# A change to a kernel

A Trainium2 kernel in raw Bass. Each change is traced through the code before it is run; then its result is given, and at the end why.

## The inputs

From the reference program:

~~~python
kernel_name = 'mk_vit_tower_d1_tok_img512_r4_83a207'
~~~

The reference program's inputs, by name, type and shape:

~~~text
x: float32 [64, 3, 112, 112]
L0_tok_W_patch: float32 [768, 128]
L0_tok_b_patch: float32 [128]
L0_tok_pos_embed: float32 [1, 49, 128]
L0_tok_W_coord: float32 [128, 8]
L0_tok_b_coord: float32 [8]
L0_tok_W_spinor: float32 [128, 4]
L0_tok_b_spinor: float32 [4]
L0_tok_W_embed: float32 [8, 128]
L0_tok_b_embed: float32 [128]
L0_tok_ln_gamma: float32 [128]
L0_tok_ln_beta: float32 [128]
L0_tok_W_out: float32 [128, 128]
L0_tok_b_out: float32 [128]
L0_attn_Lambda_re: float32 [128, 64]
L0_attn_Lambda_im: float32 [128, 64]
L0_attn_P: float32 [128, 64, 2]
L0_attn_B: float32 [128, 64, 2]
L0_attn_C: float32 [128, 64, 2]
L0_attn_D: float32 [128]
L0_attn_log_step: float32 [128]
L0_ffn_gate_w: float32 [8, 128]
L0_ffn_gate_b: float32 [8]
L0_ffn_sw1: float32 [2, 512, 128]
L0_ffn_sb1: float32 [2, 512]
L0_ffn_sw2: float32 [2, 128, 512]
L0_ffn_sb2: float32 [2, 128]
L0_ffn_rw1: float32 [8, 512, 128]
L0_ffn_rb1: float32 [8, 512]
L0_ffn_rw2: float32 [8, 128, 512]
L0_ffn_rb2: float32 [8, 128]
~~~

## The kernel

This version passes the check below. Parts that the changes do not touch are left out, as marked.

~~~python
from contextlib import ExitStack
import concourse.bass as bass
from concourse import mybir
F32 = mybir.dt.float32
F32R = mybir.dt.float32r
F16 = mybir.dt.float16
BF16 = mybir.dt.bfloat16
I32 = mybir.dt.int32
U32 = mybir.dt.uint32
ALU = mybir.AluOpType
ACT = mybir.ActivationFunctionType
AX = mybir.AxisListType
B, C, IMG, P = 64, 3, 112, 16
NH = IMG // P
L = NH * NH
D = 128
DC, DS = 8, 4
N = 64
F = 512
FO = F // 128
NS, E = 2, 8
NX = NS + E
T = B * L
PAIR = 2 * L
NPAIR = B // 2
GP = 4
GT = GP * PAIR
NG = T // GT
TILES = 4
# ... lines 30 to 34 left out
CH = HP // TILES
CONV_H = 16
CONVS = D // CONV_H
HB = 4
HALF = HB // 2
W_OUT = 3
W_CONV = 12
W_END = 17
LN_EPS = 1e-5
KIND = 8
BLK = 256
NB = (2 * T + E * (BLK - 1)) // BLK
SLOTS = NB * BLK
# ... lines 48 to 61 stand in the diff
NV = V_B1 + NX * FO
def tower(nc, x, W_patch, b_patch, pos_embed, W_coord, b_coord, W_spinor, b_spinor, W_embed, b_embed,
# ... lines 64 to 66 left out
    with ctx:
        base = (nc.sbuf_base + 31) // 32 * 32
        end = {}
        def place(name, shape, region, dt=F32):
            size = 2 if dt in (F16, BF16) else 4
            for n in shape[1:]:
                size *= n
            at = end[region]
            end[region] = (at + size + 31) // 32 * 32
            return nc.alloc_sbuf_tensor_at(name, shape, dt, offset=at)
        def region(name, start, size):
            end[name] = start
            return start + size
# ... lines 80 to 86 stand in the diff
        base_h = at
        at = region("h", at, SH)
# ... lines 89 to 114 left out
        Wp = place("Wp", [128, KT, D], "a")
        wout = place("wout", [D, D], "a")
# ... lines 117 to 140 stand in the diff
        hot = [place(f"hot{i}", [PAIR, NPAIR, E], "y") for i in range(2)]
        red = place("red", [PAIR, NPAIR], "y")
# ... lines 143 to 172 left out
        mv2 = place("mv2", [PAIR, NPAIR, 2], "y")
        rs2 = place("rs2", [PAIR, NPAIR], "y")
# ... lines 175 to 183 stand in the diff
        Vr = place("Vr", [128, HP, KIND], "b1")
# ... lines 185 to 196 left out
        assert end["b1"] <= end["b"] - SB_ // 2, (end["b1"], end["b"])
        raw1 = place("raw1", [128, NX * FO, D], "st")
# ... lines 199 to 206 stand in the diff
        assert end["g"] <= base_h, (end["g"], base_h)
        h = place("h", [PAIR, NPAIR, D], "h")
# ... lines 209 to 213 left out
        ident = place("ident", [128, 128], "k")
# ... lines 215 to 219 left out
        vcol = place("vcol", [D, NV], "k")
# ... lines 221 to 240 left out
        ksb = place("ksb", [L, D], "k")
# ... lines 242 to 263 stand in the diff
        bias_ready = sem("bias_ready")
        b_ready, sq_ready, rec_ready, q_ready = (sem(n) for n in ("b_ready", "sq_ready", "rec_ready", "q_ready"))
        cauchy_done, kf_ready, kf_T, kk_ready, at_ready, k_T, k_ready = (sem(n) for n in (
            "cauchy_done", "kf_ready", "kf_T", "kk_ready", "at_ready", "k_T", "k_ready"))
        tp_done = [sem(f"tp_done{i}") for i in range(2)]
        tp_copied = [sem(f"tp_copied{i}") for i in range(2)]
        x_sorted = [sem(f"x_sorted{c}") for c in range(C)]
        proj_done, xT_ready, a_done, mani_read, xtok_ready, xtok_used, xn_ready = (
            [sem(f"{n}{i}") for i in range(2)] for n in
            ("proj_done", "xT_ready", "a_done", "mani_read", "xtok_ready", "xtok_used", "xn_ready"))
        xnT_done, xnT_ready, wout_done, h_ready, u_ready = (
            [sem(f"{n}{i}") for i in range(2)] for n in
            ("xnT_done", "xnT_ready", "wout_done", "h_ready", "u_ready"))
# ... lines 277 to 319 stand in the diff
            return v.unsqueeze(0)
        def over_l(v, k):
            return v[:, bass.ds(CH * k, CH)].unsqueeze(2).broadcast_to([128, CH, L])
        def cauchy_b(engine, ops, k):
            ops.tensor_tensor(bT[:, :, :], over_l(s2, k), tan2[:, :].unsqueeze(1).broadcast_to([128, CH, L]), ALU.mult)
            engine.drain()
            ops.tensor_tensor(bT[:, :, :], bT[:, :, :], over_l(par[:, 7, :], k), ALU.subtract).then_inc(b_ready, 1)
        def conv_weights(i):
            return W_CONV + i * (W_END - W_CONV) // CONVS
# ... lines 329 to 333 left out
        def _(sp_):
# ... lines 335 to 378 left out
            sp_.wait_ge(cauchy_done, TILES)
            zero_block(1, 0, HB, ld_zero)
            sp_.wait_ge(k_ready, 1)
            sp_.dma_start(kpad[:, 0:L, :].rearrange("b l d -> l b d"), ksb[:, :].rearrange("l (b d) -> l b d", b=HB)).then_inc(st_k, 16)
            sp_.wait_ge(st_k, 16)
            for block in range(HALF, HB):
                toeplitz(block)
# ... lines 386 to 410 stand in the diff
                        sp_.wait_ge(scattered[i], 16 * TILES_OF * (NB // 2))
                if c >= 2:
                    sp_.wait_ge(out_ready, c - 1)
                for k in range(2):
                    part = rd[T * k + GT * c:T * k + GT * (c + 1), :].rearrange("(p i) d -> i p d", p=GP)
                    sp_.dma_start(rk[c % 2][:, k, :, :], part).then_inc(ld_r[c % 2], 16)
            def store(c):
                sp_.wait_ge(out_ready, c + 1)
                dst_ = out.rearrange("b l d -> (b l) d")[GT * c:GT * (c + 1), :].rearrange("(p i) d -> i p d", p=GP)
                sp_.dma_start(dst_, osb[c % 2][:, :, :]).then_inc(st_out[c % 2], 16)
# ... lines 421 to 427 stand in the diff
                load_routed(c)
            for c in range(NG):
# ... lines 430 to 435 left out
        def _(pool):
# ... lines 437 to 466 left out
            for k in range(TILES + 1):
                if k < TILES:
# ... lines 469 to 472 left out
                    for b in range(2):
                        part, cols, turn = slice(64 * b, 64 * b + 64), slice(KIND * b, KIND * (b + 1)), slice(CH * k, CH * (k + 1))
# ... lines 475 to 512 left out
            def gather(i):
                if i >= AHEAD:
                    pool.wait_ge(tin_done, i - AHEAD + 1)
                for t in range(TILES_OF):
                    at = TILES_OF * i + t
                    G.indirect_dma_start(out=xg[i % AHEAD][:, t, :], out_offset=None, in_=yd[:, :],
                                         in_offset=bass.IndirectOffsetOnAxis(ap=take[:, at:at + 1], axis=0)).then_inc(gathered[i % AHEAD], 16)
            def scatter(i):
                pool.wait_ge(og_ready, i + 1)
                for t in range(TILES_OF):
                    at = TILES_OF * i + t
# ... lines 524 to 531 stand in the diff
                if i + AHEAD < NB:
                    gather(i + AHEAD)
                scatter(i)
        @block.scalar
        def _(act):
            act.dma_start(ident[:, :], c_ident).then_inc(ld_par, 16)
# ... lines 538 to 554 left out
            def back(k, half):
                act.wait_ge(xnT_done[half], k + 1)
                nc.scalar.activation(xnT[half][:, :], bank[7 - half][:, 0:GT], ACT.Identity, scale=vcol[:, V_GAMMA:V_GAMMA + 1],
                                     bias=vcol[:, V_BETA:V_BETA + 1]).then_inc(xnT_ready[half], 1)
# ... lines 559 to 561 left out
            def conv_input(k, half):
                act.wait_ge(rstd_ready[1], k + 1)
                for g in range(GP):
                    n = GP * half + g
                    last = nc.scalar.activation(u[:, 2 * GP * k + n, :], h[:, 2 * GP * k + n, :], ACT.Identity,
                                                scale=rstd[1][:, n:n + 1], bias=shift[:, n:n + 1])
# ... lines 568 to 597 left out
            nc.scalar.activation(s2[:, :], bank[4][:, 0:HP], ACT.Exp, scale=-1.0).then_inc(s2_ready, 1)
# ... lines 599 to 601 left out
            tile(TILES - 1, False, False)
# ... lines 603 to 609 stand in the diff
                back(TILES - 1, half)
# ... lines 611 to 613 left out
            nc.scalar.copy(ksb[:, :], bank[3][0:L, 384:512]).then_inc(k_ready, 1)
# ... lines 615 to 619 left out
            for i in range(CONVS):
# ... lines 621 to 623 left out
                nc.scalar.copy(cv[i % 2][:, :].rearrange("p (s t) -> p s t", s=4),
                               bank[3 + 4 * (i % 2)][:, 0:4 * PAIR].rearrange("p (s t) -> p s t", s=4)[:, :, ::-1]).then_inc(conv_copied, 1)
# ... lines 626 to 638 stand in the diff
                    act.wait_ge(gate_done, c - 1)
# ... lines 640 to 673 stand in the diff
                    act.wait_ge(out_ready, c - 1)
                for g in range(GP):
                    p = GP * c + g
# ... lines 677 to 710 stand in the diff
        def _(dve):
            V = nc.vector
            dve.wait_ge(ld_par, 16 * 7)
            V.tensor_copy(lsrep[:, :, :], lsraw[:, :].unsqueeze(2).broadcast_to([HP, 2, N])).then_inc(lsrep_ready, 1)
# ... lines 715 to 784 left out
            def at_roots():
# ... lines 786 to 796 left out
                tt(10, t[0], t[1], ALU.subtract)
                V.tensor_tensor(t[11], t[2], t[3], ALU.add).then_inc(at_ready, 1)
# ... lines 799 to 810 stand in the diff
                    first_norm(k - 1)
                    cauchy_r(k)
# ... lines 813 to 857 left out
            V.tensor_tensor(blo[:, :, :], brow[:, :, :], bhi[:, :, :].bitcast(F32), ALU.subtract).then_inc(bias_ready, 1)
# ... lines 859 to 861 left out
            with dve.Fori(1, TILES - 1) as k:
                tile(k, False, True)
# ... lines 864 to 869 stand in the diff
                n = GP + g
                p = 2 * GP * (TILES - 1) + n
                last = V.tensor_scalar(u[:, p, :], h[:, p, :], mv[1][:, n, 0:1], rstd[1][:, n:n + 1], ALU.subtract, ALU.mult)
            last.then_inc(u_ready[1], 1)
            low_weights(4, W_CONV)
            for i in range(CONVS):
                low_weights(conv_weights(i), conv_weights(i + 1))
                dve.wait_ge(conv_T, i + 1)
                part = h[:, :, conv_channel(i):conv_channel(i) + CONV_H]
                V.tensor_tensor(part, part, bank[4 + i % 3][0:PAIR, :].rearrange("p (c g) -> p g c", c=CONV_H),
                                ALU.add).then_inc(conv_read, 1)
            dve.drain()
            def second_stats(c):
                for g in range(GP):
                    V.bn_stats(st2[:, GP * c + g, :], h[:, GP * c + g, :])
                dve.drain()
                for g in range(GP):
                    last = V.bn_aggr(mv2[:, GP * c + g, :], st2[:, GP * c + g, :])
                last.then_inc(stats2, 1)
# ... lines 889 to 906 stand in the diff
                V.tensor_tensor(part, part, bank[5][0:PAIR, :].rearrange("p (g d) -> p g d", g=GP), ALU.add).then_inc(h_added, 1)
            def wide(v):
                return v[:, :].unsqueeze(2).broadcast_to([PAIR, NPAIR, E])
            def gate_logits():
                dve.wait_ge(gate_done, NG)
# ... lines 912 to 943 left out
            def sort_places():
# ... lines 945 to 984 left out
                V.tensor_copy(rh[:, :], posi[:, :])
# ... lines 986 to 993 stand in the diff
                V.tensor_tensor(Am[b][:, :, :], rowof[:, 0:NQ, :], qh[:, js].unsqueeze(1).broadcast_to([PAIR, NQ, JG]), ALU.is_equal)
                dve.drain()
                ids = idh[:, JG * (g % 2):JG * (g % 2 + 1)]
                V.tensor_tensor(Av[b][:, :, :], Am[b][:, :, :], ids.unsqueeze(1).broadcast_to([PAIR, NQ, JG]), ALU.mult).then_inc(hot_ready, 1)
            def slot_tokens():
                dve.wait_ge(inv_T, NJ // JG)
                V.tensor_copy(inv[:, :, :], bank[6][:, 0:2 * NQ].rearrange("p (k q) -> p k q", k=2))
                dve.drain()
                V.tensor_tensor(who[:, :], inv[:, 0, :], inv[:, 1, :], ALU.add)
                V.tensor_scalar(inv[:, 1, :], inv[:, 1, :], 0.0, float(T), ALU.not_equal, ALU.mult)
                dve.drain()
                V.tensor_scalar(flag[:, :], who[:, :], 0.0, None, ALU.is_gt)
                V.scalar_tensor_tensor(inv[:, 0, :], who[:, :], 0.0, dump[:, :], ALU.is_equal, ALU.mult)
                dve.drain()
                V.scalar_tensor_tensor(srcf[:, :], who[:, :], float(T // 2), flag[:, :], ALU.add, ALU.subtract)
                V.tensor_tensor(inv[:, 0, :], inv[:, 0, :], inv[:, 1, :], ALU.add)
# ... lines 1010 to 1023 stand in the diff
                    p = GP * c + g
                    V.scalar_tensor_tensor(h[:, p, :], rk[c % 2][:, 1, g, :], cwk[1][:, p:p + 1], h[:, p, :], ALU.mult, ALU.add)
                dve.drain()
                dve.wait_ge(scl_ready, c + 1)
# ... lines 1028 to 1072 stand in the diff
        def _(pe):
            MM, TP = nc.tensor.matmul, nc.tensor.transpose
            def to_columns(dst, src):
                rows_ = src.shape[0]
                return TP(dst, src, ident[0:rows_, 0:rows_])
# ... lines 1078 to 1184 left out
                tile(k, False)
            def transpose_weights(lo, hi):
                for i in range(lo, hi):
                    if i >= 3:
                        pe.wait_ge(w_lo, i - 2)
                    for o in range(FO):
                        src = raw1[:, i * FO + o, :] if i < NX else raw2[:, i - NX, o * 128:(o + 1) * 128]
                        last = to_columns(bank[i % 3][:, o * 128:(o + 1) * 128], src)
                    last.then_inc(w_T, 1)
            def convolve(i):
                block, at = divmod(conv_channel(i), D // HB)
# ... lines 1196 to 1230 left out
            for half in range(2):
                pe.wait_ge(u_ready[half], TILES)
                pe.wait_ge(h_ready[half], TILES)
                pe.wait_ge(xnT_ready[half], TILES)
# ... lines 1235 to 1238 left out
                    transpose_conv(i - 1)
# ... lines 1240 to 1252 stand in the diff
                for g in range(GP):
                    p = GP * c + g
                    last = MM(bank[7][0:PAIR, p * E:(p + 1) * E], y32[c % 2][:, g * PAIR:(g + 1) * PAIR], gwT[:, :], start=True, stop=True)
                last.then_inc(gate_done, 1)
            def three(dst_, hi_w, lo_w, hi_x, lo_x, start, stop):
# ... lines 1258 to 1295 stand in the diff
                if c >= 1:
                    pe.wait_ge(h_added, c)
                for g in range(GP):
                    last = TP(bank[5][0:PAIR, g * D:(g + 1) * D], acc[:, g * PAIR:(g + 1) * PAIR], ident[:, :])
                last.then_inc(sum_T, 1)
# ... lines 1301 to 1306 left out
            def invert(g):
                pe.wait_ge(hot_ready, g + 1)
                b, k = g % 2, g // 2
                for j in range(JG):
                    last = MM(bank[6][:, NQ * k:NQ * (k + 1)], Bm[b][:, :, j], Av[b][:, :, j],
                              start=b == 0 and j == 0, stop=b == 1 and j == JG - 1)
                last.then_inc(inv_T, 1)
            def transpose_in(i):
                pe.wait_ge(gathered[i % AHEAD], 16 * TILES_OF * (i // AHEAD + 1))
# ... lines 1316 to 1365 stand in the diff
        "L0_attn_P", "L0_attn_B", "L0_attn_C", "L0_attn_D", "L0_attn_log_step", "L0_ffn_gate_w",
        "L0_ffn_gate_b", "L0_ffn_sw1", "L0_ffn_sb1", "L0_ffn_sw2", "L0_ffn_sb2", "L0_ffn_rw1",
        "L0_ffn_rb1", "L0_ffn_rw2", "L0_ffn_rb2"]
def kernel(**inputs):
# ... lines 1370 to 1387 left out
    for name, a in arrays.items():
        args.append(nc.dram_tensor(name, a.shape, _mybir.dt.from_np(a.dtype), kind="ExternalInput").ap())
    args.append(nc.dram_tensor("out", (B, L, D), _mybir.dt.float32, kind="ExternalOutput").ap())
# ... lines 1391 to 1393 left out
~~~

## The check

Each version is built for the chip and then run in the instruction-level simulator with its race detector on. The run must end, and the outputs must be finite and agree with the reference within bounds. A version can fail by a data race, a semaphore race, a deadlock, NaN or inf, wrong values, a read of memory that it has not written, or a refusal by the build. The simulator fills memory that was never written with NaN and refuses most reads of bytes that still belong to an earlier tile.

## Change 1, to the kernel above

~~~diff
--- before.py
+++ after.py
@@ -48,14 +48,22 @@
 TILES_OF = BLK // 128
 NQ = SLOTS // 128
 NSH = NG * NS
-NU = NSH + NB
-RA = FO + 2 * F
-RB = 2 + 2 * FO * D
+RA = FO + F
+RB = FO * D + D
 NJ = NPAIR * 2
 JG = 16
 NCNT = (T + BLK - 1) // BLK
-S_EXP = 8
 AHEAD = 4
+LEAD = 12
+EVERY = 6
+ORDER = list(range(LEAD))
+for _i in range(NB):
+    ORDER.append(NSH + _i)
+    if _i % EVERY == EVERY - 1 and LEAD + _i // EVERY < NSH:
+        ORDER.append(LEAD + _i // EVERY)
+AT = {n: q for q, n in enumerate(ORDER)}
+NU = len(ORDER)
+S_EXP = 4
 V_BPATCH, V_GAMMA, V_BETA, V_RB2 = 0, 1, 2, 3
 V_SB2 = V_RB2 + E
 V_B1 = V_SB2 + NS
@@ -80,7 +88,7 @@
         def sem(name):
             return ctx.enter_context(nc.semaphore(name))
         at = base
-        SA, SB_, SC, SH = 2 * NS * F * 8 + E * (RA + RB) * 4, PAIR * D * 4, 2 * NX * F * 4, NPAIR * D * 4
+        SA, SB_, SC, SH = 2 * NX * F * 8, PAIR * D * 4, 2 * NX * F * 4, NPAIR * D * 4
         region("w", at, SA); at = region("a", at, SA)
         region("y", at, SB_); region("b1", at, 0); at = region("b", at, SB_)
         region("su", at, SC); region("cv", at, 0); region("st", at, SC); at = region("g", at, SC)
@@ -117,24 +125,18 @@
         wce = place("wce", [D, D], "a")
         assert end["a"] <= base + SA, (end["a"] - base, SA)
         ws1 = place("ws1", [D, NS, 2, F], "w", F32R)
-        region("wb", end["w"], 0)
         sta = place("sta", [128, E, RA], "w")
-        region("wb_end", end["w"], 0)
-        ws2 = place("ws2", [128, NS, 2, FO * D], "w", F32R)
+        ws2 = place("ws2", [128, NS, FO * D], "w")
         stb = place("stb", [128, E, RB], "w")
-        assert end["w"] <= base + SA, (end["w"], base + SA)
-        wba = [place(f"wba{i}", [128, RA], "wb", F32R) for i in range(2)]
-        wbb = [place(f"wbb{i}", [128, RB], "wb", F32R) for i in range(2)]
-        Bm = [place(f"Bm{i}", [PAIR, 128, JG], "wb", F16) for i in range(2)]
-        Am = [place(f"Am{i}", [PAIR, NQ, JG], "wb", F16) for i in range(2)]
-        Av = [place(f"Av{i}", [PAIR, NQ, JG], "wb", F16) for i in range(2)]
-        assert end["wb"] <= end["wb_end"], (end["wb"], end["wb_end"])
+        wba = [place(f"wba{i}", [128, RA], "w") for i in range(2)]
+        wbb = [place(f"wbb{i}", [128, RB], "w") for i in range(2)]
+        rbb = place("rbb", [128, E, D], "w")
+        assert end["w"] <= base + SA, (end["w"] - base, SA)
         Tt = place("Tt", [PAIR, HB, PAIR, D // HB], "b")
         region("rk", end["y"], 0)
         yh = place("yh", [D, T], "y", F32R)
         yl = place("yl", [D, T], "y", F32R)
         rk_end = end["y"]
-        ym = [place(f"ym{i}", [PAIR, GP, D], "y") for i in range(2)]
         y32 = [place(f"y32{i}", [D, GT], "y") for i in range(2)]
         acc = place("acc", [D, GT], "y")
         lg, pr, eq, rank = (place(n, [PAIR, NPAIR, E], "y") for n in ("lg", "pr", "eq", "rank"))
@@ -175,9 +177,7 @@
         sf2 = place("sf2", [PAIR, NPAIR], "y")
         assert end["y"] <= end["b"], (end["y"], end["b"])
         xg = [place(f"xg{i}", [128, TILES_OF, D], "x") for i in range(AHEAD)]
-        xh = [place(f"xh{i}", [D, BLK], "x", F32R) for i in range(2)]
-        xl = [place(f"xl{i}", [D, BLK], "x", F32R) for i in range(2)]
-        of = [place(f"of{i}", [D, BLK], "x") for i in range(2)]
+        x32 = [place(f"x32{i}", [D, BLK], "x") for i in range(2)]
         og = [place(f"og{i}", [128, TILES_OF, D], "x") for i in range(2)]
         rowof = place("rowof", [PAIR, 128, JG], "x", F16)
         assert end["x"] <= end["u"] + SH, (end["x"], end["u"])
@@ -199,8 +199,10 @@
         raw2 = place("raw2", [D, NX, F], "st")
         cv = [place(f"cv{i}", [128, 4 * PAIR], "cv") for i in range(2)]
         gf = [place(f"gf{i}", [128, FO, GT], "g") for i in range(2)]
-        gh = [place(f"gh{i}", [128, FO, GT], "g", F32R) for i in range(2)]
-        gl = [place(f"gl{i}", [128, FO, GT], "g", F32R) for i in range(2)]
+        Bm = [place(f"Bm{i}", [PAIR, 128, JG], "g", F16) for i in range(2)]
+        Am = [place(f"Am{i}", [PAIR, NQ, JG], "g", F16) for i in range(2)]
+        Av = [place(f"Av{i}", [PAIR, NQ, JG], "g", F16) for i in range(2)]
+        ym = [place(f"ym{i}", [PAIR, GP, D], "g") for i in range(4)]
         first = place("first", [PAIR, E, NPAIR], "g")
         more = place("more", [PAIR, E, NCNT], "g")
         owner = place("owner", [1, NB, E], "g")
@@ -242,22 +244,21 @@
         rev = place("rev", [PAIR, E], "k")
         assert end["k"] <= nc.sbuf_usable_end, (end["k"], nc.sbuf_usable_end)
         kpad = nc.dram_tensor("kpad", [HB, 2 * L, D // HB], F32).ap()
-        wda = nc.dram_tensor("wda", [E, 128, RA], F32).ap()
-        wdb = nc.dram_tensor("wdb", [E, 128, RB], F32).ap()
         yd = nc.dram_tensor("yd", [T, D], F32).ap()
         rd = nc.dram_tensor("rd", [2 * T + SLOTS, D], F32).ap()
         bank = [ctx.enter_context(nc.psum_tensor(f"bank{i}", [128, 512], F32)) for i in range(8)]
         ld_par, ld_tok, ld_vec, ld_wp = sem("ld_par"), sem("ld_tok"), sem("ld_vec"), sem("ld_wp")
         ld_x = [sem(f"ld_x{c}") for c in range(C)]
         ld_raw, ld_skip, ld_zero, ld_zero0 = sem("ld_raw"), sem("ld_skip"), sem("ld_zero"), sem("ld_zero0")
+        ld_rbb = sem("ld_rbb")
         ld_toep = [sem(f"ld_toep{i}") for i in range(HB)]
         ld_wa = [sem(f"ld_wa{i}") for i in range(2)]
         ld_wb = [sem(f"ld_wb{i}") for i in range(2)]
         gathered = [sem(f"gathered{i}") for i in range(AHEAD)]
         scattered = [sem(f"scattered{i}") for i in range(2)]
         ld_r = [sem(f"ld_r{i}") for i in range(2)]
-        st_zero, st_k, st_w, st_out = sem("st_zero"), sem("st_k"), sem("st_w"), [sem(f"st_out{i}") for i in range(2)]
-        st_y = [sem(f"st_y{i}") for i in range(2)]
+        st_zero, st_k, st_out = sem("st_zero"), sem("st_k"), [sem(f"st_out{i}") for i in range(2)]
+        st_y = [sem(f"st_y{i}") for i in range(4)]
         lsrep_ready, par_T, ls_T, vec_T = sem("lsrep_ready"), sem("par_T"), sem("ls_T"), sem("vec_T")
         wcT_ready, wce_T, tok_const, s2_ready = sem("wcT_ready"), sem("wce_T"), sem("tok_const"), sem("s2_ready")
         zero_ready, coef_ready, pool_const = sem("zero_ready"), sem("coef_ready"), sem("pool_const")
@@ -277,43 +278,36 @@
         stats_ready, rstd_ready = ([sem(f"{n}{i}") for i in range(2)] for n in ("stats_ready", "rstd_ready"))
         w_T, w_hi, w_lo = sem("w_T"), sem("w_hi"), sem("w_lo")
         conv_done, conv_copied, conv_T, conv_read = sem("conv_done"), sem("conv_copied"), sem("conv_T"), sem("conv_read")
-        stats2, rstd2, y_ready, y_T, yh_ready, yl_ready = (sem(n) for n in ("stats2", "rstd2", "y_ready", "y_T", "yh_ready", "yl_ready"))
+        stats2, rstd2, y_T, yh_ready, yl_ready = (sem(n) for n in ("stats2", "rstd2", "y_T", "yh_ready", "yl_ready"))
+        y_ready = [sem(f"y_ready{i}") for i in range(2)]
         gate_done, lg_ready, exp_ready, sel_ready, rank_T = (sem(n) for n in (
             "gate_done", "lg_ready", "exp_ready", "sel_ready", "rank_T"))
         sort_const, sort_tables, own_ready, hot_ready, inv_T, idx_ready = (sem(n) for n in (
             "sort_const", "sort_tables", "own_ready", "hot_ready", "inv_T", "idx_ready"))
         up_done, act_done, split_done, down_done = sem("up_done"), sem("act_done"), sem("split_done"), sem("down_done")
         acc_ready, sum_T, h_added = sem("acc_ready"), sem("sum_T"), sem("h_added")
-        tin_done, xh_ready, xl_ready, of_ready, tout_done, og_ready = (sem(n) for n in (
-            "tin_done", "xh_ready", "xl_ready", "of_ready", "tout_done", "og_ready"))
+        tin_done, x_ready, og_ready = (sem(n) for n in ("tin_done", "x_ready", "og_ready"))
         scl_ready, out_ready = sem("scl_ready"), sem("out_ready")
         block = ctx.enter_context(nc.Block())
-        def weights(i, part):
+        def weights(i):
+            if i < NS:
+                return ws1[:, i, 0, :]
             if i < NX:
-                return ws1[:, i, part, :] if i < NS else sta[:, i - NS, FO + F * part:FO + F * (part + 1)].bitcast(F32R)
-            i -= NX
-            return ws2[:, i, part, :] if i < NS else stb[:, i - NS, 2 + F * part:2 + F * (part + 1)].bitcast(F32R)
-        def unit(n):
-            if n < NSH:
-                c, e = n // NS, n % NS
-                return GT, yh[:, GT * c:GT * (c + 1)], yl[:, GT * c:GT * (c + 1)]
-            i = n - NSH
-            return BLK, xh[i % 2][:, :], xl[i % 2][:, :]
-        def up_weights(n, o, part):
-            at = o * 128 + F * part
-            if n < NSH:
-                return ws1[:, n % NS, part, o * 128:(o + 1) * 128]
-            return wba[(n - NSH) % 2][:, FO + at:FO + at + 128]
-        def down_weights(n, o, part):
-            at = o * D + F * part
-            if n < NSH:
-                return ws2[:, n % NS, part, o * D:(o + 1) * D]
-            return wbb[(n - NSH) % 2][:, 2 + at:2 + at + D]
-        def up_bias(n, o):
+                return sta[:, i - NS, FO:FO + F]
+            if i < NX + NS:
+                return ws2[:, i - NX, :]
+            return stb[:, i - NX - NS, 0:FO * D]
+        def shared_at(q):
+            return 0 <= q < NU and ORDER[q] < NSH
+        def routed_at(q):
+            return 0 <= q < NU and ORDER[q] >= NSH
+        def width(q):
+            return GT if ORDER[q] < NSH else BLK
+        def bias1(n, o):
             if n < NSH:
                 at = V_B1 + FO * (n % NS) + o
                 return vcol[:, at:at + 1]
-            return wba[(n - NSH) % 2][:, o:o + 1].bitcast(F32)
+            return wba[(n - NSH) % 2][:, o:o + 1]
         def tokens(c):
             return bass.ds(GT * c, GT)
         def rows(v):
@@ -386,25 +380,21 @@
             zero_block(0, 0, HALF, ld_zero0)
             for block in range(HALF):
                 toeplitz(block)
-            for e in range(E):
-                sp_.wait_ge(w_lo, NS + e + 1)
-                sp_.dma_start(wda[e], sta[:, e, :]).then_inc(st_w, 16)
-            for e in range(E):
-                sp_.wait_ge(w_lo, NX + NS + e + 1)
-                sp_.dma_start(wdb[e], stb[:, e, :]).then_inc(st_w, 16)
+            for half in range(2):
+                sp_.wait_ge(proj_done[half], TILES)
+            sp_.dma_start(rbb[:, :, :], rb2.unsqueeze(0).broadcast_to([128, E, D])).then_inc(ld_rbb, 16)
             def store_y(c):
-                sp_.wait_ge(y_ready, c + 1)
+                sp_.wait_ge(y_ready[c % 2], c // 2 + 1)
                 dst_ = yd[GT * c:GT * (c + 1), :].rearrange("(p i) d -> i p d", p=GP)
-                sp_.dma_start(dst_, ym[c % 2][:, :, :]).then_inc(st_y[c % 2], 16)
+                sp_.dma_start(dst_, ym[c % 4][:, :, :]).then_inc(st_y[c % 4], 16)
             def load_weights(i):
-                n = NSH + i
                 e = sp_.value_load(ownint[0:1, i:i + 1], min_val=0, max_val=E - 1)
                 if i >= 2:
-                    sp_.wait_ge(act_done, FO * (n - 1))
-                sp_.dma_start(wba[i % 2][:, :].bitcast(F32), wda[bass.ds(e, 1)].rearrange("e p f -> (e p) f")).then_inc(ld_wa[i % 2], 16)
+                    sp_.wait_ge(act_done, FO * (AT[NSH + i - 2] + 1))
+                sp_.dma_start(wba[i % 2][:, :], sta[:, bass.ds(e, 1), :].rearrange("p e f -> p (e f)")).then_inc(ld_wa[i % 2], 16)
                 if i >= 2:
-                    sp_.wait_ge(of_ready, i - 1)
-                sp_.dma_start(wbb[i % 2][:, :].bitcast(F32), wdb[bass.ds(e, 1)].rearrange("e p f -> (e p) f")).then_inc(ld_wb[i % 2], 16)
+                    sp_.wait_ge(og_ready, i - 1)
+                sp_.dma_start(wbb[i % 2][:, :], stb[:, bass.ds(e, 1), :].rearrange("p e f -> p (e f)")).then_inc(ld_wb[i % 2], 16)
             def load_routed(c):
                 if c == 0:
                     for i in range(2):
@@ -421,7 +411,7 @@
             for c in range(NG):
                 store_y(c)
             sp_.wait_ge(own_ready, 1)
-            sp_.wait_ge(st_w, 16 * 2 * E)
+            sp_.wait_ge(w_lo, 2 * NX)
             for i in range(NB):
                 load_weights(i)
             for c in range(2):
@@ -524,8 +514,8 @@
                     G.indirect_dma_start(out=rd[:, :], out_offset=bass.IndirectOffsetOnAxis(ap=give[:, at:at + 1], axis=0),
                                          in_=og[i % 2][:, t, :], in_offset=None).then_inc(scattered[i % 2], 16)
             pool.wait_ge(idx_ready, 1)
-            for i in range(2):
-                pool.wait_ge(st_y[i], 16 * NG // 2)
+            for i in range(4):
+                pool.wait_ge(st_y[i], 16 * NG // 4)
             for i in range(AHEAD):
                 gather(i)
             for i in range(NB):
@@ -603,7 +593,7 @@
             def high_weights(lo, hi):
                 for i in range(lo, hi):
                     act.wait_ge(w_T, i + 1)
-                    nc.scalar.copy(weights(i, 0), bank[i % 3][:, :]).then_inc(w_hi, 1)
+                    nc.scalar.copy(weights(i), bank[i % 3][:, :]).then_inc(w_hi, 1)
             keep_sums(TILES - 1)
             high_weights(0, W_OUT)
             for half in range(2):
@@ -626,13 +616,13 @@
                 high_weights(conv_weights(i), conv_weights(i + 1))
             def norm(c):
                 act.wait_ge(rstd2, c + 1)
-                if c >= 2:
-                    act.wait_ge(y_T, c - 1)
-                    act.wait_ge(st_y[c % 2], 16 * (c // 2))
+                if c >= 4:
+                    act.wait_ge(y_T, c - 3)
+                    act.wait_ge(st_y[c % 4], 16 * (c // 4))
                 for g in range(GP):
                     p = GP * c + g
-                    last = nc.scalar.activation(ym[c % 2][:, g, :], h[:, p, :], ACT.Identity, scale=rs2[:, p:p + 1], bias=sf2[:, p:p + 1])
-                last.then_inc(y_ready, 1)
+                    last = nc.scalar.activation(ym[c % 4][:, g, :], h[:, p, :], ACT.Identity, scale=rs2[:, p:p + 1], bias=sf2[:, p:p + 1])
+                last.then_inc(y_ready[c % 2], 1)
             def high_y(c):
                 act.wait_ge(y_T, c + 1)
                 if c >= 2:
@@ -640,34 +630,18 @@
                     act.wait_ge(yl_ready, c - 1)
                 nc.scalar.copy(y32[c % 2][:, :], bank[6][:, 0:GT])
                 nc.scalar.copy(yh[:, tokens(c)], bank[6][:, 0:GT]).then_inc(yh_ready, 1)
-            def gelu(n):
-                width, _, _ = unit(n)
+            def gelu(q):
+                n = ORDER[q]
                 for o in range(FO):
-                    act.wait_ge(up_done, FO * n + o + 1)
-                    if o == 0 and n >= 2:
-                        act.wait_ge(split_done, 2 * (n - 1))
-                    last = nc.scalar.activation(gf[n % 2][:, o, 0:width], bank[o][:, 0:width], ACT.Gelu, bias=up_bias(n, o))
-                    if o == FO - 1:
-                        if n >= 2:
-                            act.wait_ge(down_done, n - 1)
-                        last = nc.scalar.activation(gh[n % 2][:, o, 0:width], bank[o][:, 0:width], ACT.Gelu, bias=up_bias(n, o))
-                    last.then_inc(act_done, 1)
+                    act.wait_ge(up_done, FO * q + o + 1)
+                    if o == 0 and q >= 2:
+                        act.wait_ge(down_done, q - 1)
+                    nc.scalar.activation(gf[q % 2][:, o, 0:width(q)], bank[o][:, 0:width(q)], ACT.Gelu, bias=bias1(n, o)).then_inc(act_done, 1)
             def total(c):
-                act.wait_ge(down_done, NS * (c + 1))
+                act.wait_ge(down_done, AT[NS * c + NS - 1] + 1)
                 if c >= 1:
                     act.wait_ge(sum_T, c)
                 nc.scalar.activation(acc[:, :], bank[4][:, 0:GT], ACT.Identity, bias=sb2s[:, 0:1]).then_inc(acc_ready, 1)
-            def high_x(i):
-                act.wait_ge(tin_done, i + 1)
-                if i >= 2:
-                    act.wait_ge(up_done, FO * (NSH + i - 1))
-                nc.scalar.copy(xh[i % 2][:, :], bank[6][:, 0:BLK]).then_inc(xh_ready, 1)
-            def result(i):
-                act.wait_ge(down_done, NSH + i + 1)
-                if i >= 2:
-                    act.wait_ge(tout_done, i - 1)
-                nc.scalar.activation(of[i % 2][:, :], bank[4 + i % 2][:, 0:BLK], ACT.Identity,
-                                     bias=wbb[i % 2][:, 0:1].bitcast(F32)).then_inc(of_ready, 1)
             def scale_routed(c):
                 act.wait_ge(ld_r[c % 2], 32 * (c // 2 + 1))
                 if c >= 2:
@@ -677,34 +651,24 @@
                     last = nc.scalar.mul(scl[c % 2][:, g, :], rk[c % 2][:, 0, g, :], cwk[0][:, p:p + 1])
                 last.then_inc(scl_ready, 1)
             high_weights(W_END, 2 * NX)
-            for c in range(2):
-                norm(c)
+            norm(0)
+            norm(2)
             high_y(0)
             gelu(0)
-            for u_ in range(NSH):
-                if u_ % 2 == 0 and u_ >= 2:
-                    total(u_ // 2 - 1)
-                if u_ + 2 < NG:
-                    norm(u_ + 2)
-                if u_ + 1 < NG:
-                    high_y(u_ + 1)
-                if u_ == S_EXP:
+            for q in range(NU):
+                if shared_at(q - 1) and ORDER[q - 1] % NS == NS - 1:
+                    total(ORDER[q - 1] // NS)
+                if 2 * q + 1 < NG:
+                    high_y(2 * q + 1)
+                if 2 * q + 4 < NG:
+                    norm(2 * q + 4)
+                if q == S_EXP:
                     act.wait_ge(lg_ready, 1)
                     nc.scalar.activation(pr[:, :, :], lg[:, :, :], ACT.Exp).then_inc(exp_ready, 1)
-                if u_ + 1 < NSH:
-                    gelu(u_ + 1)
-            total(NG - 1)
-            for i in range(2):
-                high_x(i)
-            gelu(NSH)
-            for i in range(NB):
-                if i >= 1:
-                    result(i - 1)
-                if i + 2 < NB:
-                    high_x(i + 2)
-                if i + 1 < NB:
-                    gelu(NSH + i + 1)
-            result(NB - 1)
+                if q + 1 < NU:
+                    gelu(q + 1)
+                if 2 * q + 2 < NG:
+                    high_y(2 * q + 2)
             for c in range(NG):
                 scale_routed(c)
         @block.vector
@@ -799,12 +763,13 @@
             def low_weights(lo, hi):
                 for i in range(lo, hi):
                     dve.wait_ge(w_hi, i + 1)
-                    last = V.tensor_tensor(weights(i, 1), bank[i % 3][:, :], weights(i, 0).bitcast(F32), ALU.subtract)
-                    if NS <= i < NX:
+                    if i < NS:
+                        last = V.tensor_tensor(ws1[:, i, 1, :], bank[i % 3][:, :], weights(i).bitcast(F32), ALU.subtract)
+                    elif i < NX:
                         last = V.tensor_copy(sta[:, i - NS, 0:FO], vcol[:, V_B1 + FO * i:V_B1 + FO * (i + 1)])
-                    if i >= NX + NS:
-                        e = i - NX - NS
-                        last = V.tensor_copy(stb[:, e, 0:2], vcol[:, V_RB2 + e:V_RB2 + e + 1].broadcast_to([D, 2]))
+                    else:
+                        e = max(i - NX - NS, 0)
+                        last = V.tensor_copy(stb[:, e, FO * D:RB], rbb[:, e, :])
                     last.then_inc(w_lo, 1)
             def tile(k, first, more):
                 if not first:
@@ -864,6 +829,7 @@
             tile(TILES - 1, False, False)
             for half in range(2):
                 output_stats(TILES - 1, half)
+            dve.wait_ge(ld_rbb, 16)
             low_weights(1, 4)
             dve.wait_ge(rstd_ready[1], TILES)
             for g in range(GP):
@@ -889,18 +855,15 @@
             def low_y(c):
                 dve.wait_ge(yh_ready, c + 1)
                 V.tensor_tensor(yl[:, tokens(c)], y32[c % 2][:, :], yh[:, tokens(c)].bitcast(F32), ALU.subtract).then_inc(yl_ready, 1)
-            def split(n):
-                width, _, _ = unit(n)
-                for p in range(2):
-                    dve.wait_ge(act_done, FO * n + 2 * p + 2)
-                    if p == 0 and n >= 2:
-                        dve.wait_ge(down_done, n - 1)
-                    span = slice(2 * p, 2 * p + 2)
-                    own = slice(2 * p, 2 * p + 2 - p)
-                    V.tensor_copy(gh[n % 2][:, own, 0:width], gf[n % 2][:, own, 0:width])
-                    dve.drain()
-                    V.tensor_tensor(gl[n % 2][:, span, 0:width], gf[n % 2][:, span, 0:width],
-                                    gh[n % 2][:, span, 0:width].bitcast(F32), ALU.subtract).then_inc(split_done, 1)
+            def norm(c):
+                dve.wait_ge(rstd2, c + 1)
+                if c >= 4:
+                    dve.wait_ge(y_T, c - 3)
+                    dve.wait_ge(st_y[c % 4], 16 * (c // 4))
+                for g in range(GP):
+                    p = GP * c + g
+                    last = V.tensor_scalar(ym[c % 4][:, g, :], h[:, p, :], mv2[:, p, 0:1], rs2[:, p:p + 1], ALU.subtract, ALU.mult)
+                last.then_inc(y_ready[c % 2], 1)
             def add_shared(c):
                 dve.wait_ge(sum_T, c + 1)
                 part = h[:, GP * c:GP * (c + 1), :]
@@ -986,8 +949,6 @@
                 dve.drain()
             def one_hots(g):
                 b, js = g % 2, slice(JG * g, JG * (g + 1))
-                if g == 0:
-                    dve.wait_ge(st_w, 16 * 2 * E)
                 if g >= 2:
                     dve.wait_ge(inv_T, g - 1)
                 V.tensor_tensor(Bm[b][:, :, :], rowof[:, :, :], rh[:, js].unsqueeze(1).broadcast_to([PAIR, 128, JG]), ALU.is_equal)
@@ -1010,14 +971,17 @@
                 dve.drain()
                 V.tensor_copy(take[:, :], srcf[:, :])
                 V.tensor_tensor(give[:, :], srcf[:, :], inv[:, 0, :], ALU.add).then_inc(idx_ready, 1)
-            def low_x(i):
-                dve.wait_ge(xh_ready, i + 1)
-                V.tensor_tensor(xl[i % 2][:, :], bank[6][:, 0:BLK], xh[i % 2][:, :].bitcast(F32), ALU.subtract).then_inc(xl_ready, 1)
+            def keep_x(i):
+                dve.wait_ge(tin_done, i + 1)
+                if i >= 2:
+                    dve.wait_ge(up_done, FO * (AT[NSH + i - 2] + 1))
+                V.tensor_copy(x32[i % 2][:, :], bank[6][:, 0:BLK]).then_inc(x_ready, 1)
             def rows_out(i):
-                dve.wait_ge(tout_done, i + 1)
+                dve.wait_ge(down_done, AT[NSH + i] + 1)
                 if i >= 2:
                     dve.wait_ge(scattered[i % 2], 16 * TILES_OF * (i // 2))
-                V.tensor_copy(og[i % 2][:, :, :].rearrange("p t d -> p (t d)"), bank[7][:, 0:BLK]).then_inc(og_ready, 1)
+                V.tensor_tensor(og[i % 2][:, :, :], bank[7][:, 0:BLK].rearrange("p (t d) -> p t d", d=D),
+                                wbb[i % 2][:, FO * D:RB].unsqueeze(1).broadcast_to([128, TILES_OF, D]), ALU.add).then_inc(og_ready, 1)
             def combine(c):
                 dve.wait_ge(ld_r[c % 2], 32 * (c // 2 + 1))
                 for g in range(GP):
@@ -1028,45 +992,49 @@
                 if c >= 2:
                     dve.wait_ge(st_out[c % 2], 16 * (c // 2))
                 V.tensor_tensor(osb[c % 2][:, :, :], h[:, GP * c:GP * (c + 1), :], scl[c % 2][:, :, :], ALU.add).then_inc(out_ready, 1)
-            for c in range(3):
+            for c in range(4):
                 second_stats(c)
             low_weights(W_END, 2 * NX)
             dve.wait_ge(sort_const, 1)
             V.tensor_scalar(low[:, :], colf[:, 0:PAIR], pidf[0:PAIR, 0:1], None, ALU.is_gt)
             V.tensor_copy(idh[:, :], idf[:, :]).then_inc(sort_tables, 1)
+            norm(1)
             low_y(0)
-            for u_ in range(NSH):
-                if u_ + 3 < NG:
-                    second_stats(u_ + 3)
-                if u_ + 1 < NG:
-                    low_y(u_ + 1)
-                split(u_)
-                if u_ % 2 == 1 and u_ >= 3:
-                    add_shared(u_ // 2 - 1)
-                if u_ == S_EXP - 1:
+            norm(3)
+            for q in range(NU):
+                if shared_at(q - 2) and ORDER[q - 2] % NS == NS - 1:
+                    add_shared(ORDER[q - 2] // NS)
+                if routed_at(q - 1):
+                    rows_out(ORDER[q - 1] - NSH)
+                for i in range(2):
+                    if q == AT[NSH] - 2 + i:
+                        keep_x(i)
+                if routed_at(q + 1) and 1 <= ORDER[q + 1] - NSH < NB - 1:
+                    keep_x(ORDER[q + 1] - NSH + 1)
+                for c in (2 * q + 4, 2 * q + 5):
+                    if c < NG:
+                        second_stats(c)
+                if 2 * q + 1 < NG:
+                    low_y(2 * q + 1)
+                if 2 * q + 5 < NG:
+                    norm(2 * q + 5)
+                if 2 * q + 2 < NG:
+                    low_y(2 * q + 2)
+                if q == S_EXP:
                     gate_logits()
-                if u_ == S_EXP:
                     gate_probs()
-                if u_ == S_EXP + 1:
+                if q == S_EXP + 1:
                     gate_second()
-                if u_ == S_EXP + 2:
                     sort_places()
-                if S_EXP + 3 <= u_ < S_EXP + 7:
-                    one_hots(u_ - S_EXP - 3)
-            slot_tokens()
-            add_shared(NG - 1)
-            for i in range(2):
-                low_x(i)
-            split(NSH)
-            for i in range(NB):
-                if i >= 2:
-                    rows_out(i - 2)
-                if i + 2 < NB:
-                    low_x(i + 2)
-                if i + 1 < NB:
-                    split(NSH + i + 1)
-            for i in range(NB - 2, NB):
-                rows_out(i)
+                if S_EXP + 2 <= q < S_EXP + 6:
+                    one_hots(q - S_EXP - 2)
+                if q == S_EXP + 6:
+                    slot_tokens()
+            for c in range(NG):
+                if AT[NS * c + NS - 1] >= NU - 2:
+                    add_shared(c)
+            if ORDER[NU - 1] >= NSH:
+                rows_out(ORDER[NU - 1] - NSH)
             for c in range(NG):
                 combine(c)
         @block.tensor
@@ -1240,13 +1208,13 @@
             transpose_conv(CONVS - 1)
             transpose_weights(W_END, 2 * NX)
             def transpose_y(c):
-                pe.wait_ge(y_ready, c + 1)
+                pe.wait_ge(y_ready[c % 2], c // 2 + 1)
                 if c == 0:
                     pe.wait_ge(conv_read, CONVS)
                 else:
                     pe.wait_ge(yh_ready, c)
                 for g in range(GP):
-                    last = to_columns(bank[6][:, g * PAIR:(g + 1) * PAIR], ym[c % 2][:, g, :])
+                    last = to_columns(bank[6][:, g * PAIR:(g + 1) * PAIR], ym[c % 4][:, g, :])
                 last.then_inc(y_T, 1)
             def gate(c):
                 pe.wait_ge(yh_ready, c + 1)
@@ -1258,38 +1226,44 @@
                 MM(dst_, hi_w, hi_x, start=start, stop=False)
                 MM(dst_, hi_w, lo_x, start=False, stop=False)
                 return MM(dst_, lo_w, hi_x, start=False, stop=stop)
-            def up(n):
-                width, hi_x, lo_x = unit(n)
+            def up(q):
+                n = ORDER[q]
+                i, c = n - NSH, n // NS
                 if n < NSH:
-                    pe.wait_ge(yl_ready, n // NS + 1)
+                    pe.wait_ge(yl_ready, c + 1)
                 else:
-                    pe.wait_ge(xl_ready, n - NSH + 1)
-                    pe.wait_ge(ld_wa[n % 2], 16 * ((n - NSH) // 2 + 1))
+                    pe.wait_ge(x_ready, i + 1)
+                    pe.wait_ge(ld_wa[i % 2], 16 * (i // 2 + 1))
                 for o in range(FO):
-                    if n >= 1:
-                        pe.wait_ge(act_done, FO * (n - 1) + o + 1)
-                    three(bank[o][:, 0:width], up_weights(n, o, 0), up_weights(n, o, 1), hi_x, lo_x, True, True).then_inc(up_done, 1)
-            def down(n):
-                width, _, _ = unit(n)
-                if n < NSH:
-                    at, begin, last_ = 4, n % NS == 0, n % NS == NS - 1
-                    if begin and n >= NS:
-                        pe.wait_ge(acc_ready, n // NS)
-                else:
-                    i = n - NSH
-                    at, begin, last_ = 4 + i % 2, True, True
-                    pe.wait_ge(ld_wb[i % 2], 16 * (i // 2 + 1))
-                    if i == 0:
-                        pe.wait_ge(acc_ready, NG)
-                    if i == 1:
-                        pe.wait_ge(h_added, NG)
-                    if i >= 2:
-                        pe.wait_ge(of_ready, i - 1)
+                    if q >= 1:
+                        pe.wait_ge(act_done, FO * (q - 1) + o + 1)
+                    part = slice(o * 128, (o + 1) * 128)
+                    if n < NSH:
+                        last = three(bank[o][:, 0:GT], ws1[:, n % NS, 0, part], ws1[:, n % NS, 1, part], yh[:, tokens(c)], yl[:, tokens(c)],
+                                     True, True)
+                    else:
+                        last = MM(bank[o][:, 0:BLK], wba[i % 2][:, FO + o * 128:FO + (o + 1) * 128], x32[i % 2][:, :], start=True, stop=True)
+                    last.then_inc(up_done, 1)
+            def down_shared(q):
+                n = ORDER[q]
+                begin, last_ = n % NS == 0, n % NS == NS - 1
+                if begin and n >= NS:
+                    pe.wait_ge(acc_ready, n // NS)
                 for o in range(FO):
-                    if o % 2 == 0:
-                        pe.wait_ge(split_done, 2 * n + o // 2 + 1)
-                    last = three(bank[at][:, 0:width], down_weights(n, o, 0), down_weights(n, o, 1), gh[n % 2][:, o, 0:width],
-                                 gl[n % 2][:, o, 0:width], begin and o == 0, last_ and o == FO - 1)
+                    pe.wait_ge(act_done, FO * q + o + 1)
+                    last = MM(bank[4][:, 0:GT], ws2[:, n % NS, o * D:(o + 1) * D], gf[q % 2][:, o, :], start=begin and o == 0,
+                              stop=last_ and o == FO - 1)
+                last.then_inc(down_done, 1)
+            def down_routed(q):
+                i = ORDER[q] - NSH
+                pe.wait_ge(ld_wb[i % 2], 16 * (i // 2 + 1))
+                if i >= 1:
+                    pe.wait_ge(og_ready, i)
+                pe.wait_ge(act_done, FO * (q + 1))
+                for t in range(TILES_OF):
+                    for o in range(FO):
+                        last = MM(bank[7][:, D * t:D * (t + 1)], gf[q % 2][:, o, 128 * t:128 * (t + 1)], wbb[i % 2][:, o * D:(o + 1) * D],
+                                  start=o == 0, stop=o == FO - 1)
                 last.then_inc(down_done, 1)
             def transpose_sum(c):
                 pe.wait_ge(acc_ready, c + 1)
@@ -1316,50 +1290,42 @@
                 if i == 0:
                     pe.wait_ge(idx_ready, 1)
                 if i >= 1:
-                    pe.wait_ge(xl_ready, i)
+                    pe.wait_ge(x_ready, i)
                 for t in range(TILES_OF):
-                    at = 128 * t
-                    last = TP(bank[6][:, at:at + 128], xg[i % AHEAD][:, t, :], ident[:, :])
+                    last = TP(bank[6][:, 128 * t:128 * (t + 1)], xg[i % AHEAD][:, t, :], ident[:, :])
                 last.then_inc(tin_done, 1)
-            def transpose_out(i):
-                pe.wait_ge(of_ready, i + 1)
-                if i >= 1:
-                    pe.wait_ge(og_ready, i)
-                for t in range(TILES_OF):
-                    at = 128 * t
-                    last = TP(bank[7][:, at:at + D], of[i % 2][:, 128 * t:128 * (t + 1)], ident[:, :])
-                last.then_inc(tout_done, 1)
             transpose_y(0)
             gate(0)
             pe.wait_ge(w_lo, 2 * NX)
             up(0)
-            for u_ in range(NSH):
-                if u_ + 1 < NG:
-                    transpose_y(u_ + 1)
-                if u_ == S_EXP + 2:
+            for q in range(NU):
+                if 2 * q + 1 < NG:
+                    transpose_y(2 * q + 1)
+                if q == S_EXP + 2:
                     count_places()
-                if S_EXP + 4 <= u_ < S_EXP + 8:
-                    invert(u_ - S_EXP - 4)
-                if u_ + 1 < NSH:
-                    up(u_ + 1)
-                if u_ + 1 < NG:
-                    gate(u_ + 1)
-                down(u_)
-                if u_ % 2 == 0 and u_ >= 2:
-                    transpose_sum(u_ // 2 - 1)
-            transpose_sum(NG - 1)
-            for i in range(2):
-                transpose_in(i)
-            up(NSH)
-            for i in range(NB):
-                if i + 2 < NB:
-                    transpose_in(i + 2)
-                if i + 1 < NB:
-                    up(NSH + i + 1)
-                down(NSH + i)
-                if i >= 1:
-                    transpose_out(i - 1)
-            transpose_out(NB - 1)
+                if S_EXP + 3 <= q < S_EXP + 7:
+                    invert(q - S_EXP - 3)
+                for i in range(2):
+                    if q == AT[NSH] - 2 + i:
+                        transpose_in(i)
+                if routed_at(q + 1) and 1 <= ORDER[q + 1] - NSH < NB - 1:
+                    transpose_in(ORDER[q + 1] - NSH + 1)
+                if q + 1 < NU:
+                    up(q + 1)
+                if 2 * q + 2 < NG:
+                    transpose_y(2 * q + 2)
+                if 2 * q + 1 < NG:
+                    gate(2 * q + 1)
+                if shared_at(q):
+                    down_shared(q)
+                else:
+                    down_routed(q)
+                if 2 * q + 2 < NG:
+                    gate(2 * q + 2)
+                if shared_at(q - 1) and ORDER[q - 1] % NS == NS - 1:
+                    transpose_sum(ORDER[q - 1] // NS)
+            if shared_at(NU - 1) and ORDER[NU - 1] % NS == NS - 1:
+                transpose_sum(ORDER[NU - 1] // NS)
 _INS = ["x", "L0_tok_W_patch", "L0_tok_b_patch", "L0_tok_pos_embed", "L0_tok_W_coord", "L0_tok_b_coord",
         "L0_tok_W_spinor", "L0_tok_b_spinor", "L0_tok_W_embed", "L0_tok_b_embed", "L0_tok_ln_gamma",
         "L0_tok_ln_beta", "L0_tok_W_out", "L0_tok_b_out", "L0_attn_Lambda_re", "L0_attn_Lambda_im",
~~~

### Trace

1. Hunks in order.
 - Constants: `RA`=516, `RB`=640, `LEAD`=12, `EVERY`=6, `ORDER`, `AT`, `NU`, `S_EXP` 8→4.
 - `SA` becomes 81920. Region "w": `ws2`, `sta`, `stb`, `wba`, `wbb` shrink to F32 and `rbb` is new. `ym` (4 copies), `Bm`, `Am`, `Av` move to "g". `gh`, `gl`, `xh`, `xl`, `of` go and `x32` comes.
 - DRAM `wda`/`wdb` and `st_w` go. Semaphores: `ld_rbb`, four `st_y`, two `y_ready`, `x_ready`.
 - Sync: `rbb` load, `store_y` by parity, `load_weights` from SBUF, `w_lo` wait.
 - Pool: waits on four `st_y`.
 - Scalar: single-pass `gelu`, even `norm`, new loop over q.
 - Vector: odd `norm`, `keep_x`, `rows_out` with bias add, new loop.
 - Tensor: `up`, `down_shared` (bank 4), `down_routed` (bank 7), transposes in bank 6, new loop.

2. Numbers. L=49, T=3136, PAIR=98, GT=392, NG=8, NSH=16. NB=(6272+2040)//256=32. `ORDER` is 0..11, then routed 0..5, then 12, routed 6..11, 13, and so on; NU=48. Thus AT[NSH]=12, the first routed unit at position 12.

3. Space in "w". ws1 8192, sta 16512, ws2 4096, stb 20480, wba 2×2080, wbb 2×2560, rbb 4096 give 62656 of 81920, so it fits. In "g": gf 12544, Bm 8192, Am 4096, Av 4096, ym 8192 give 37120, against 37632 before, so what follows moves down. The contents of "a" are partly left out, so its assert against the 192 bytes smaller `SA` cannot be added up.

4. Does `ym` in "g" overwrite raw weights still being read? `ym` lies at 28928..37120, inside `raw2`. Scalar's `norm(0)` follows `high_weights(W_END, 2 * NX)`, whose last trip waits `w_T` at 20, and Vector's `norm(1)` follows `low_weights`, whose last trip waits `w_hi` at 20. All transposes of `raw2` are complete by then; `act.wait_ge(w_T, i + 1)` closes it.

5. Is `rbb` written before it is read? `dve.wait_ge(ld_rbb, 16)` precedes `low_weights(1, 4)`, and `rbb` is first read at i=10. The write waits for both `proj_done` at TILES. The readers of the bytes at 58560..62656 of "a" are left out, so whether that covers all of them is not shown.

6. Handling of `y`. `y_ready[0]` is raised by Scalar for 0,2,4,6 and `y_ready[1]` by Vector for 1,3,5,7, each in ascending order; `store_y` waits `c // 2 + 1`. For c=4, reuse of `ym[0]` waits `y_T` ≥ 1 and `st_y[0]` ≥ 16. Pool waits each `st_y` at 32, two stores each. The counts agree.

7. Reuse of routed weights. `load_weights(2)` waits `act_done` ≥ 4·13=52, after the last bias read of routed 0, and `og_ready` ≥ 1, after `rows_out(0)` has read `wbb[0]`. The first loads wait `w_lo` ≥ 20, which follows both copies into `sta` and `stb`. These are ordered.

8. First trips of the loop. Vector at q=0 runs `second_stats(4)`, `second_stats(5)`, `low_y(1)`, `norm(5)`, `low_y(2)`; Scalar runs `high_y(1)`, `norm(4)`, `gelu(1)`, `high_y(2)`; Tensor runs `transpose_y(1)`, `up(1)`, `transpose_y(2)`, `gate(1)`, `down_shared(0)`, `gate(2)`. Bank 6 passes y(1) to y(2) once `yh_ready` is 2, and the y32 copy precedes that increment on Scalar. No cycle shows here.

9. Trips around the sort. Vector: q=4 `gate_logits`, `gate_probs`; q=5 `gate_second`, `sort_places`; q=6..9 `one_hots(0..3)`; q=10 `slot_tokens`, from `if q == S_EXP + 6`. Tensor: q=6 `count_places`; q=7..10 `invert(0..3)`. `slot_tokens` waits `inv_T` at NJ/JG = 4, which Tensor reaches at q=10.

10. Does the first routed input come after the indices on every queue? On Tensor at q=10, `invert(3)` precedes `transpose_in(0)`, because `q == AT[NSH] - 2 + i` gives 10 for i=0. `transpose_in(0)` waits `gathered[0]` ≥ 32 and `idx_ready` ≥ 1. Pool's gathers stand behind `pool.wait_ge(idx_ready, 1)`. Tensor therefore needs Vector's `slot_tokens` at q=10.

11. On Vector at q=10 the body's order is: `add_shared` test, `rows_out` test, then the `keep_x` test `if q == AT[NSH] - 2 + i`, true for i=0, and only at the end `if q == S_EXP + 6: slot_tokens()`. `keep_x(0)` begins with `dve.wait_ge(tin_done, i + 1)`, so it needs `tin_done` ≥ 1. That increment is in `transpose_in(0)`, which needs `idx_ready`. `idx_ready` is raised by the last instruction of `slot_tokens`, behind `keep_x(0)` on the same queue.

12. Could anything else raise these? `idx_ready` appears as an increment only on `V.tensor_copy(take...)`'s successor, the write of `give`; `tin_done` only at the end of `transpose_in`. The Trainium skill's architecture overview gives each engine its own instruction stream, joined to others only through semaphores, and its PSUM page makes Vector's queue strict FIFO, so the wait in `keep_x(0)` holds back `slot_tokens`. The cycle Vector → Tensor → Pool → Vector (and Tensor → Vector directly) has no exit. In the removed code `slot_tokens()` preceded `low_x`, so the order was inverted by the new loop with `S_EXP + 6` = `AT[NSH] - 2` = 10.

13. Remaining places, briefly. `down_routed` uses bank 7 after `og_ready` ≥ i, and for i=0 `gate` regions were read before `slot_tokens`. F32 operands meet F32 and F32R meet F32R in every matmul. `keep_x(2)` at q=12 waits `up_done` ≥ 4·13, and Tensor issues `up(12)` in trip 11, so later trips would be consistent.

14. Weighing. The stop at q=10 is certain on every schedule and needs no hidden line; the unseen size of "a" and the `rbb` overlay are only possibilities. The forecast is that Vector waits for ever in `keep_x(0)`, with Tensor and Pool waiting on `idx_ready`, and the run ends as a deadlock.

Verdict before the run: it deadlocks (chance of passing: 3 in 100).

### Result

The version failed with a data race.

~~~text
RaceCondition: Single-core race (core 0)
WRITE(stb_85) without proper synchronization with prior op WRITE(stb_85) which is DVE instruction #300, but this WRITE is only synchronized with DVE instructions through #298.
Prior Instruction I-3154 : DVE TensorCopy wait:S[w_hi]>=11 out=[dt.float32@stb_85_set+512:[[5120, 128], [1, 128]]] in=[dt.float32@rbb_90_set:[[1024, 128], [1, 128]]]  update:S[w_lo]++1
Current Instruction I-3156 : DVE TensorCopy wait:S[w_hi]>=12 out=[dt.float32@stb_85_set+512:[[5120, 128], [1, 128]]] in=[dt.float32@rbb_90_set:[[1024, 128], [1, 128]]]  update:S[w_lo]++1
~~~

## Trying a fix

The message names two Vector copies into `stb`, columns from 512 (`FO * D`), expert 0: I-3154 waits `w_hi` at 11, so i=10, and I-3156 waits at 12, so i=11. In `low_weights` the new `max(i - NX - NS, 0)` gives e=0 for i=10, 11 and 12. The current write is synchronized only through #298, the prior one is #300. `w_hi` comes from Scalar and does not order them; i=12 repeats the slip. A repair must order these three writes while keeping one `w_lo` increment per trip; a drain after trips 10 and 11 does that. The `sta` writes use distinct experts. Steps 10 to 12 found a separate deadlock: at q=10 `keep_x(0)` precedes `slot_tokens`. Moving `slot_tokens` to the trip's start mends that too.

~~~diff
--- before.py
+++ after.py
@@ -772,4 +772,6 @@
                         last = V.tensor_copy(stb[:, e, FO * D:RB], rbb[:, e, :])
                     last.then_inc(w_lo, 1)
+                    if NX <= i < NX + NS:
+                        dve.drain()
             def tile(k, first, more):
                 if not first:
@@ -1003,4 +1005,6 @@
             norm(3)
             for q in range(NU):
+                if q == S_EXP + 6:
+                    slot_tokens()
                 if shared_at(q - 2) and ORDER[q - 2] % NS == NS - 1:
                     add_shared(ORDER[q - 2] // NS)
@@ -1029,6 +1033,4 @@
                 if S_EXP + 2 <= q < S_EXP + 6:
                     one_hots(q - S_EXP - 2)
-                if q == S_EXP + 6:
-                    slot_tokens()
             for c in range(NG):
                 if AT[NS * c + NS - 1] >= NU - 2:
~~~

Each repeated write of expert 0's bias now follows a drain, and all `w_lo` counts stay the same. At q=10 `slot_tokens` needs only `inv_T` at 4, which Tensor reaches before `transpose_in(0)`, so `idx_ready` no longer stands behind `keep_x(0)`. No space changes. The remaining risk is a fault that the first one hid: likely candidates are the left-out sorting code, its banks, and the new placement in "g". Chance of passing: 77 in 100.

The patched version passed the check.

The pass confirms that the drains order the repeated `stb` writes, and shows no deadlock once `slot_tokens` precedes `keep_x(0)`; neither hunk was run alone, nor on a chip. The race is cured, though expert 0's bias is still copied three times. A repair need not order three copies: copying expert 0's bias once, with the `w_lo` increments kept, would leave nothing to order. The drains change no byte that these copies write. The second may add order that is not needed: i=12 follows a `conv_T` wait whose source is left out.

## Why change 1 failed

Deciding rule, from the message and the pass: one Vector write over another counts as unordered unless a wait covers it, queue order notwithstanding; a `drain()` also serves. The earlier kernel copied a bias into `stb` only for i ≥ NX + NS, a distinct e each time. Only the checker objects to this pair: the source is the same, so either order leaves the same bytes.

Second fault: on one in-order queue, a wait must not precede the instruction that its signal depends on.

The trace in hindsight. Step 5 met the place: it named `low_weights` and "first read at i=10", but asked only about `rbb`, not about the bytes that the copies write. Expanding `e` for i=10, 11 and 12, then following `w_hi` back to `pe.wait_ge(w_lo, i - 2)`, would have shown three writes to one slice, and at i=11 a wait that covers Vector only through i=8. Step 7 likewise passed over the copies into `stb` by counting `w_lo` to 20.

Step 14 was wrong that the run ends as a deadlock: these writes come well before q=10, and the race is raised there. Its forecast also has Tensor waiting on `idx_ready`, but `transpose_in(0)` would stop first at its wait on `gathered[0]`, which depends on `idx_ready` through Pool. Step 1 is wrong that `sta` and `stb` shrink to F32: both were F32 before, and they shrink by losing their low parts. The cycle of steps 10 to 12 still follows from the printed lines, but no run met it, because the race ended the failing version's run first. The patched version removes it by putting `slot_tokens()` at the head of the trip.

To carry over. When a loop's destination index is clamped with `max` or the like, write out the index for each trip at the clamp. To pass this check, two trips on Vector that write the same bytes need a wait or a drain that covers the earlier write, even on one queue and with equal values.
